# Extending the unsplit fp32 start-up groups of the CIN kernel from three to five, with matching waits on the scalar and tensor engines

A Trainium2 kernel in raw Bass, reviewed for correctness before it was run.

## The reference

~~~python
import numpy as np
import jax
import jax.numpy as jnp
def _softmax(x, axis=-1):
    return jax.nn.softmax(x, axis=axis)
def _gelu(x):
    return jax.nn.gelu(x, approximate=True)
def _silu(x):
    return jax.nn.silu(x)
def _sigmoid(x):
    return jax.nn.sigmoid(x)
def _layernorm(x, axis=-1, eps=1e-05):
    m = jnp.mean(x, axis=axis, keepdims=True)
    v = jnp.var(x, axis=axis, keepdims=True)
    return (x - m) / jnp.sqrt(v + eps)
def _scatter_add(tgt, idx, src, axis=0):
    return tgt.at[idx].add(src)
def _segment_sum(src, seg, n):
    return jax.ops.segment_sum(src, seg, n)
kernel_name = 'mk_rec_standalone_d1_rec_r8_cf6735'
def setup_inputs(seed: int=0):
    np.random.seed(seed)
    _w = jnp.asarray
    def _rec_inputs():
        import jax
        import jax.numpy as jnp
        _rk = jax.random.key(seed)
        r_sparse_embed = -0.000928989 + 1.00043 * jax.random.normal(jax.random.fold_in(_rk, 1), (512, 32, 16), jnp.float32)
        return r_sparse_embed
    r_sparse_embed = _rec_inputs()
    def _L0_rec_setup():
        import jax, jax.numpy as jnp
        import numpy as np
        NUM_FIELD = 32
        EMBED_DIM = 16
        BATCH = 256
        def _cin(x0, conv_params, split_flags):
            B, _, D = x0.shape
            x = x0
            results = []
            for (W, b), split in zip(conv_params, split_flags):
                h = x.shape[1]
                z = jnp.einsum('bhd,bmd->bhmd', x, x0).reshape(B, h * x0.shape[1], D)
                xk = jax.nn.relu(jnp.einsum('oc,bcd->bod', W, z) + b[None, :, None])
                if split:
                    half = xk.shape[1] // 2
                    x, xk = (xk[:, :half], xk[:, half:])
                else:
                    x = xk
                results.append(xk)
            return jnp.sum(jnp.concatenate(results, axis=1), axis=2)
        key = jax.random.key(seed)
        ks = jax.random.split(key, 6)
        def xavier(k, shape):
            fan_in, fan_out = (shape[1], shape[0])
            lim = np.sqrt(6.0 / (fan_in + fan_out))
            return jax.random.uniform(k, shape, jnp.float32, -lim, lim)
        sparse_embed = jax.random.normal(ks[0], (BATCH, NUM_FIELD, EMBED_DIM), jnp.float32)
        W1 = xavier(ks[1], (128, NUM_FIELD * 32))
        W2 = xavier(ks[2], (128, NUM_FIELD * 64))
        W3 = xavier(ks[3], (128, NUM_FIELD * 64))
        Wo = jax.random.normal(ks[4], (1, 256), jnp.float32) * np.sqrt(2.0 / (256 + 1))
        return {'sparse_embed': sparse_embed, 'W1': W1, 'b1': jnp.zeros((128,), jnp.float32), 'W2': W2, 'b2': jnp.zeros((128,), jnp.float32), 'W3': W3, 'b3': jnp.zeros((128,), jnp.float32), 'Wo': Wo, 'bo': jnp.zeros((1,), jnp.float32)}
    _L0_rec_all = _L0_rec_setup()
    _L0_rec_in = {k: v for k, v in _L0_rec_all.items() if k in ('W1', 'b1', 'W2', 'b2', 'W3', 'b3', 'Wo', 'bo')}
    del _L0_rec_all
    return {'r_sparse_embed': r_sparse_embed, 'L0_rec_W1': _L0_rec_in['W1'], 'L0_rec_b1': _L0_rec_in['b1'], 'L0_rec_W2': _L0_rec_in['W2'], 'L0_rec_b2': _L0_rec_in['b2'], 'L0_rec_W3': _L0_rec_in['W3'], 'L0_rec_b3': _L0_rec_in['b3'], 'L0_rec_Wo': _L0_rec_in['Wo'], 'L0_rec_bo': _L0_rec_in['bo']}
def reference(r_sparse_embed, L0_rec_W1, L0_rec_b1, L0_rec_W2, L0_rec_b2, L0_rec_W3, L0_rec_b3, L0_rec_Wo, L0_rec_bo):
    import jax
    import jax.numpy as jnp
    def _L0_rec_ref(sparse_embed, W1, b1, W2, b2, W3, b3, Wo, bo):
        import jax, jax.numpy as jnp
        import numpy as np
        NUM_FIELD = 32
        EMBED_DIM = 16
        BATCH = 256
        def _cin(x0, conv_params, split_flags):
            B, _, D = x0.shape
            x = x0
            results = []
            for (W, b), split in zip(conv_params, split_flags):
                h = x.shape[1]
                z = jnp.einsum('bhd,bmd->bhmd', x, x0).reshape(B, h * x0.shape[1], D)
                xk = jax.nn.relu(jnp.einsum('oc,bcd->bod', W, z) + b[None, :, None])
                if split:
                    half = xk.shape[1] // 2
                    x, xk = (xk[:, :half], xk[:, half:])
                else:
                    x = xk
                results.append(xk)
            return jnp.sum(jnp.concatenate(results, axis=1), axis=2)
        pooled = _cin(sparse_embed, [(W1, b1), (W2, b2), (W3, b3)], [True, True, False])
        return pooled @ Wo.T + bo
    y = _L0_rec_ref(r_sparse_embed, L0_rec_W1, L0_rec_b1, L0_rec_W2, L0_rec_b2, L0_rec_W3, L0_rec_b3, L0_rec_Wo, L0_rec_bo)
    return y
_drawn_inputs = setup_inputs
def setup_inputs(seed=0):
    import zlib
    import numpy as np
    out = dict(_drawn_inputs(seed))
    spreads = {'L0_rec_b1': (0.0, 0.1), 'L0_rec_b2': (0.0, 0.1), 'L0_rec_b3': (0.0, 0.1)}
    factors = {}
    for name, (base, spread) in spreads.items():
        noise = np.random.default_rng([zlib.crc32(name.encode()), seed]).standard_normal(out[name].shape)
        drawn = base * np.exp(spread * noise) if base else spread * noise
        out[name] = jnp.asarray(drawn.astype(out[name].dtype))
    for name, factor in factors.items():
        out[name] = (out[name] * factor).astype(out[name].dtype)
    return out
~~~

## The kernel before

This version passed the check below.

~~~python
from contextlib import ExitStack
import concourse.bass as bass
from concourse import mybir
F32 = mybir.dt.float32
F32R = mybir.dt.float32r
ALU = mybir.AluOpType
ACT = mybir.ActivationFunctionType
AX_X = mybir.AxisListType.X
P = 128
Q = 32
D = 16
BATCH = 512
N = BATCH * D
CH = 512
NCHUNK = N // CH
SAMPLES = CH // D
EARLY = BATCH - SAMPLES
HALF = 64
X_HALF = {1: slice(0, HALF), 2: slice(HALF, P)}
RESULTS = {1: slice(HALF, P), 2: slice(0, HALF), 3: slice(0, P)}
GT = 4
RING = 3
SPLIT = {1: (2,), 2: (3, 3, 3, 3), 3: (3, 3, 3, 3)}
BY_DVE = {1: (1,), 2: (1, 0, 1, 0), 3: (1, 0, 1, 0)}
ZX_BANK = {0: 1, 1: 0, 3: 1, 5: 0, 7: 1}
X_TILE = {1: 2, 2: 3, 3: 3}
POOL_TILE = {1: 3, 2: 1, 3: 1}
QUARTER = {1: 1, 2: 0, 3: 0}
ROWS = 2 * Q
PARTS = 3
ZT = 4
GROUPS = {layer: len(s) for layer, s in SPLIT.items()}
PER_ITER = sum(GROUPS.values())
DVE_PER_ITER = sum(n for by_dve in BY_DVE.values() for n in by_dve)
FIRST = {1: 0, 2: GROUPS[1], 3: GROUPS[1] + GROUPS[2]}
NATIVE_GROUPS = 3
NATIVE_CUT = 2
BSLOTS = 3
XSLOTS = 2
NAT1 = GT - SPLIT[1][0]
XT = GT + 2
XQ = GT
XREP = GT + 1
LOOP = (4, NCHUNK - 2)
LAYERS = {1: (2, 1, 3), 2: (3, 1, 2)}
DIRECT = {2: (1, 1), 3: (1, 0)}
HALVED = 3
def tile_places(layer):
    native = [(g, t) for g, s in enumerate(SPLIT[layer]) for t in range(GT - s)]
    split = [(g, t) for g, s in enumerate(SPLIT[layer]) for t in range(GT - s, GT)]
    return native, split
def split_part(layer, part):
    if layer == 1:
        return slice(0, sum(SPLIT[1]))
    middle = sum(SPLIT[layer][:GROUPS[layer] // 2])
    return (slice(0, middle), slice(middle, sum(SPLIT[layer])))[part]
def layers_of(i):
    return [layer for layer in in_order(i) if exists(i - layer + 1)]
def in_order(i):
    return LAYERS.get(i, (1, 2, 3)) if isinstance(i, int) else (1, 2, 3)
def positions(i):
    return [FIRST[layer] + g for layer in in_order(i) for g in range(GROUPS[layer])]
def groups_before(i):
    if isinstance(i, int) and (i < 2 or i > NCHUNK):
        return sum(GROUPS[layer] for k in range(i) for layer in layers_of(k))
    return i * PER_ITER + (sum(GROUPS[layer] for k in range(2) for layer in layers_of(k)) - 2 * PER_ITER)
def dve_tiles_before(i):
    if isinstance(i, int) and (i < 2 or i > NCHUNK):
        return sum(by_dve for k in range(i) for *_, by_dve in dve_tiles(k))
    return i * DVE_PER_ITER + (sum(by_dve for k in range(2) for *_, by_dve in dve_tiles(k)) - 2 * DVE_PER_ITER)
def dve_tiles(i):
    order = [(layer, g) for layer in layers_of(i) for g in range(GROUPS[layer])]
    return [(layer, g, 0 if is_native(groups_before(i) + k) else BY_DVE[layer][g])
            for k, (layer, g) in enumerate(order)]
def groups_through(layer, c):
    i = c + layer - 1
    if isinstance(i, int):
        here = layers_of(i)
        return groups_before(i) + sum(GROUPS[k] for k in here[:here.index(layer) + 1])
    return groups_before(i) + FIRST[layer] + GROUPS[layer]
def is_native(q):
    return isinstance(q, int) and q < NATIVE_GROUPS
def i_is(i, number):
    return isinstance(i, int) and i == number
def exists(chunk):
    return not isinstance(chunk, int) or 0 <= chunk < NCHUNK
def steps(i):
    found, q, e = [], groups_before(i), dve_tiles_before(i)
    for layer, g, by_dve in dve_tiles(i):
        found.append((FIRST[layer] + g, layer, g, q + len(found), e))
        e = e + by_dve
    return found
def parts_of(layer, g):
    by_dve = BY_DVE[layer][g]
    return GT - SPLIT[layer][g], GT + QUARTER[layer] - by_dve, by_dve
def slot_of(i, k):
    return (groups_before(i) + k) % RING if isinstance(i, int) else k % RING
assert groups_before(2) % RING == 0 and PER_ITER % RING == 0
def iterate(engine, body, last):
    for i in range(LOOP[0]):
        body(i)
    with engine.Fori(LOOP[0], LOOP[1]) as i:
        body(i)
    for i in range(LOOP[1], last + 1):
        body(i)
def cin_kernel(nc, xt, pick, w1, w2, w3, cols, bo, out):
    with ExitStack() as ctx:
        def sb(name, shape, dt=F32):
            return ctx.enter_context(nc.sbuf_tensor(name, shape, dt))
        def sem(name):
            return ctx.enter_context(nc.semaphore(name))
        nat = {layer: len(tile_places(layer)[0]) for layer in (1, 2, 3)}
        spl = {layer: len(tile_places(layer)[1]) for layer in (1, 2, 3)}
        w1_sb = sb("w1_sb", [P, 2 * GT + 2, P])
        w_raw = {1: sb("w1_sum", [P, GT * GROUPS[1], P]), 2: sb("w2_raw", [P, GT * GROUPS[2], P]),
                 3: sb("w3_raw", [P, GT * GROUPS[3], P])}
        wh = {layer: sb(f"w{layer}_high", [P, spl[layer], P], F32R) for layer in (1, 2, 3)}
        wl = {layer: sb(f"w{layer}_low", [P, spl[layer], P], F32R) for layer in (1, 2, 3)}
        wq_raw = w1_sb[:, 2 * GT:, :]
        wq = sb("wq", [P, 2, P], F32R)
        cols_sb = sb("cols_sb", [P, 5])
        bo_sb = sb("bo_sb", [1, 1])
        shifted = sb("shifted", [P, XSLOTS * XT * CH])
        b_fac = sb("b_fac", [P, BSLOTS * 8 * CH])
        z = sb("z", [P, RING, ZT, CH])
        zh = sb("zh", [P, RING, PARTS, CH], F32R)
        zl = sb("zl", [P, RING, PARTS, CH], F32R)
        x_out = {layer: sb(f"x{layer}_sb", [P, CH]) for layer in (1, 2)}
        results12 = sb("results12", [P, CH])
        results3 = sb("results3", [P, CH])
        a_rep = {2: sb("a2_rep", [P, 2, CH]), 3: sb("a3_rep", [P, 2, CH])}
        z_fifth = results3
        pick_sb = w_raw[3][0:Q, 0:2 * GT, :]
        pooled12 = sb("pooled12", [P, BATCH + SAMPLES])
        pooled3 = sb("pooled3", [P, BATCH])
        terms = sb("terms", [P, EARLY])
        ones = sb("ones", [P, 1])
        out_sb = sb("out_sb", [1, BATCH])
        def psum(name, shape):
            return ctx.enter_context(nc.psum_tensor(name, shape, F32))
        x_ps = psum("x_ps", [P, CH])
        a_ps = psum("a_ps", [P, 2, CH])
        zx_ps = psum("zx_ps", [P, 2, CH])
        y_ps = {layer: psum(f"y{layer}_ps", [P, CH]) for layer in (1, 2, 3)}
        w1_loaded = sem("w1_loaded")
        w1_rest_loaded = sem("w1_rest_loaded")
        w_loaded = {2: (sem("w2_loaded"), sem("w2_rest_loaded")),
                    3: (sem("w3_loaded"), sem("w3_rest_loaded"))}
        cols_loaded = sem("cols_loaded")
        bo_loaded = sem("bo_loaded")
        w1_summed = sem("w1_summed")
        w1_rest_summed = sem("w1_rest_summed")
        w_rounded = {layer: sem(f"w{layer}_rounded") for layer in (1, 2, 3)}
        w_split = {layer: sem(f"w{layer}_split") for layer in (1, 2, 3)}
        wq_rounded = sem("wq_rounded")
        wq_made = sem("wq_made")
        x0_loaded = sem("x0_loaded")
        x_loaded = sem("x_loaded")
        fields_loaded = sem("fields_loaded")
        pick_loaded = sem("pick_loaded")
        b0_picked = sem("b0_picked")
        b0_made = sem("b0_made")
        b_half_loaded = {c: (sem(f"b{c}_loaded"), sem(f"b{c}_rest_loaded")) for c in range(1, HALVED)}
        b_loaded = sem("b_loaded")
        x_in_psum = sem("x_in_psum")
        a_spread = {2: (sem("a2_0_spread"), sem("a2_1_spread")),
                    3: (sem("a3_0_spread"), sem("a3_1_spread"))}
        a_in_psum = {2: (sem("a2_0_in_psum"), sem("a2_1_in_psum")),
                     3: (sem("a3_0_in_psum"), sem("a3_1_in_psum"))}
        z_native_ready = sem("z_native_ready")
        z_ready = sem("z_ready")
        zh_ready = sem("zh_ready")
        zl_ready = sem("zl_ready")
        zx_ready = sem("zx_ready")
        zxh_ready = sem("zxh_ready")
        zxl_ready = sem("zxl_ready")
        pick_banks = (zx_ps[:, 0, :], zx_ps[:, 1, :], x_ps[:], y_ps[3][:])
        z_fifth_ready = sem("z_fifth_ready")
        group_used = sem("group_used")
        x_ready = {layer: sem(f"x{layer}_ready") for layer in (1, 2)}
        results_ready = {layer: sem(f"results{layer}_ready") for layer in (1, 2, 3)}
        pooled12_done = sem("pooled12_done")
        pooled3_done = sem("pooled3_done")
        zeros_set = sem("zeros_set")
        ones_set = sem("ones_set")
        terms_made = sem("terms_made")
        last_begun = sem("last_begun")
        out_summed = sem("out_summed")
        out_ready = sem("out_ready")
        out_stored = sem("out_stored")
        LAST = (NCHUNK - 1) * ROWS * CH
        X_DMAS, B_DMAS, A_DMAS = 8, 4, (2, 3)
        def bank(layer, c):
            return y_ps[2] if layer == 3 and i_is(c, NCHUNK - 1) else y_ps[layer]
        block = ctx.enter_context(nc.Block())
        @block.sync
        def _(sp):
            def rows_of(c, first, partitions, tiles):
                run = bass.AP(xt.tensor, first * CH, partitions + tiles[:-1] + [[1, LAST + tiles[-1][1]]])
                n = bass.ds(c * (ROWS * CH), tiles[-1][1])
                return run[:, n] if len(tiles) == 1 else run[:, :, n]
            def load_x(c):
                if not isinstance(c, int) or c > 1:
                    sp.wait_ge(x_loaded, (c - 1) * (16 * X_DMAS))
                place = (c % XSLOTS) * (XT * CH)
                loaded = x0_loaded if i_is(c, 0) else x_loaded
                for r in range(P // Q):
                    sp.dma_start(shifted[Q * r:Q * r + Q, bass.ds(place, GT * CH)],
                                 rows_of(c, GT * r, [[CH, Q]], [[1, GT * CH]])).then_inc(loaded, 16)
                    if r > 0 or not i_is(c, 0):
                        load_ends(c, r, place, loaded)
            def load_ends(c, r, place, loaded):
                ends = shifted[Q * r:Q * r + Q, bass.ds(place + XQ * CH, 2 * CH)].rearrange("p (t n) -> p t n", t=2)
                sp.dma_start(ends, rows_of(c, Q // 2, [[CH, Q]], [[Q // 2 * CH, 2], [1, CH]])).then_inc(loaded, 16)
            def load_b(c, parts=None):
                if not isinstance(c, int) or c > HALVED:
                    sp.wait_ge(b_loaded, (c - HALVED) * (16 * B_DMAS))
                if not isinstance(c, int) or c >= BSLOTS:
                    sp.wait_ge(z_native_ready, groups_before(c))
                for j, end, loaded in parts or ((0, 8, b_loaded),):
                    size = (end - j) * CH
                    dst = b_fac[:, bass.ds((c % BSLOTS) * (8 * CH) + j * CH, size)]
                    for m in range(4):
                        sp.dma_start(dst[Q * m:Q * m + Q], rows_of(c, 8 * m + j, [[0, Q]], [[1, size]])
                                     ).then_inc(loaded, 16)
            def spread(layer, c, halves=(0, 1)):
                sp.wait_ge(x_ready[layer], c + 1)
                top = X_HALF[layer].start
                for k, to, rows, count in ((0, 0, 0, 2), (0, 2, 0, 2), (1, 1, 0, 2), (1, 3, 0, 1), (1, 0, 1, 1)):
                    if k in halves:
                        sp.dma_start(a_rep[layer + 1][Q * to:Q * (to + count), k, :],
                                     x_out[layer][top + Q * rows:top + Q * (rows + count), :]
                                     ).then_inc(a_spread[layer + 1][k], 16)
            def load_w(layer, w, part):
                middle = nat[layer] + split_part(layer, 0).stop
                tiles = slice(0, middle) if part == 0 else slice(middle, GT * GROUPS[layer])
                sp.dma_start(w_raw[layer][:, tiles, :], w[:, tiles, :]).then_inc(w_loaded[layer][part], 16)
            def load_b_half(c, j):
                load_b(c, ((4 * j, 4 * j + 4, b_half_loaded[c][j]),))
            load_ends(0, 0, 0, fields_loaded)
            sp.dma_start(pick_sb, pick).then_inc(pick_loaded, 16)
            load_x(0)
            sp.dma_start(w1_sb[:, 0:2 * NAT1], w1[:, 0:2 * NAT1]).then_inc(w1_loaded, 16)
            sp.dma_start(w1_sb[:, 2 * NAT1:], w1[:, 2 * NAT1:]).then_inc(w1_rest_loaded, 16)
            sp.dma_start(cols_sb[:], cols).then_inc(cols_loaded, 16)
            load_w(2, w2, 0)
            load_w(2, w2, 1)
            load_x(1)
            sp.wait_ge(b0_picked, 2 * GT)
            load_w(3, w3, 0)
            load_w(3, w3, 1)
            sp.wait_ge(x_ready[1], 1)
            load_x(2)
            load_b_half(1, 0)
            load_b_half(1, 1)
            spread(2, 0, (1,))
            load_b_half(2, 0)
            spread(1, 1)
            load_b_half(2, 1)
            load_x(3)
            sp.dma_start(bo_sb[:], bo).then_inc(bo_loaded, 16)
            def body(i):
                if i_is(i, 0) or i_is(i, 1):
                    return
                if exists(i):
                    spread(1, i)
                if exists(i + 2):
                    load_x(i + 2)
                if exists(i - 1):
                    spread(2, i - 1)
                if exists(i + 1):
                    load_b(i + 1)
            iterate(sp, body, NCHUNK)
            sp.wait_ge(out_ready, 2)
            sp.dma_start(out.rearrange("b o -> o b"), out_sb[:]).then_inc(out_stored, 16)
            sp.wait_ge(out_stored, 16)
        @block.scalar
        def _(act):
            def x_to_psum(c):
                act.wait_ge(x_loaded, c * (16 * X_DMAS))
                nc.scalar.activation(x_ps[:], shifted[:, bass.ds((c % XSLOTS) * (XT * CH) + XREP * CH, CH)], ACT.Copy
                                     ).then_inc(x_in_psum, 1)
            def a_to_psum(layer, half, c):
                if isinstance(c, int) and c < DIRECT[layer][half]:
                    act.wait_ge(x_ready[layer - 1], c + 1)
                    top = X_HALF[layer - 1].start
                    size = (HALF, Q)[half]
                    for to, row in (((0, 0), (HALF, 0)), ((Q, 0), (2 * Q, Q), (3 * Q, 0), (0, Q)))[half]:
                        copy = nc.scalar.activation(a_ps[to:to + size, half, :],
                                                    x_out[layer - 1][top + row:top + row + size, :], ACT.Copy)
                    copy.then_inc(a_in_psum[layer][half], 1)
                    return
                act.wait_ge(a_spread[layer][half], (c + 1 - DIRECT[layer][half]) * (16 * A_DMAS[half]))
                nc.scalar.activation(a_ps[:, half, :], a_rep[layer][:, half, :], ACT.Copy
                                     ).then_inc(a_in_psum[layer][half], 1)
            def x_to_sbuf(layer, c):
                act.wait_ge(group_used, groups_through(layer, c))
                if i_is(c, 0) and layer == 1:
                    act.wait_ge(cols_loaded, 16)
                x = X_HALF[layer]
                for half in range(2):
                    if isinstance(c, int) and 0 < c <= DIRECT[layer + 1][half]:
                        act.wait_ge(a_in_psum[layer + 1][half], c)
                nc.scalar.activation(x_out[layer][x, :], bank(layer, c)[x, :], ACT.Relu,
                                     bias=cols_sb[x, layer - 1:layer]).then_inc(x_ready[layer], 1)
            def results_to_sbuf(layer, c):
                results, rows = (results12, results12, results3)[layer - 1], RESULTS[layer]
                if layer == 2:
                    act.wait_ge(pooled12_done, c + 1)
                elif not isinstance(c, int) or c > 0:
                    act.wait_ge(pooled12_done if layer == 1 else pooled3_done, c)
                nc.scalar.activation(results[rows, :], bank(layer, c)[rows, :], ACT.Relu,
                                     bias=cols_sb[rows, layer - 1:layer]).then_inc(results_ready[layer], 1)
            def y_to_sbuf(layer, c):
                if layer < 3:
                    x_to_sbuf(layer, c)
                else:
                    act.wait_ge(group_used, groups_through(layer, c))
                results_to_sbuf(layer, c)
            def b_from_psum(half):
                for j in range(GT * half, GT * half + GT):
                    act.wait_ge(b0_picked, j + 1)
                    nc.scalar.activation(b_fac[:, j * CH:(j + 1) * CH], pick_banks[j % GT], ACT.Copy
                                         ).then_inc(b0_made, 1)
            def round_w(layer, part):
                if layer > 1:
                    act.wait_ge(w_loaded[layer][part], 16)
                tiles = split_part(layer, part)
                nc.scalar.activation(wh[layer][:, tiles, :], w_raw[layer][:, nat[layer]:, :][:, tiles, :], ACT.Copy
                                     ).then_inc(w_rounded[layer], 1)
            b_from_psum(0)
            act.wait_ge(w1_rest_summed, 1)
            nc.scalar.activation(wq[:], wq_raw, ACT.Copy).then_inc(wq_rounded, 1)
            round_w(1, 0)
            round_w(2, 0)
            round_w(2, 1)
            def body(i):
                here = {step[0]: (step, k) for k, step in enumerate(steps(i))}
                for pos in positions(i):
                    if pos in here and not is_native(here[pos][0][3]):
                        (pos, layer, g, q, e), k = here[pos]
                        slot, (native, end, by_dve) = slot_of(i, k), parts_of(layer, g)
                        act.wait_ge(z_ready, q + 1)
                        nc.scalar.activation(zh[:, slot, 0:end - native, :], z[:, slot, native:end, :], ACT.Copy
                                             ).then_inc(zh_ready, 1)
                        if by_dve:
                            act.wait_ge(zx_ready, e + 1)
                            nc.scalar.activation(zh[:, slot, end - native, :], zx_ps[:, ZX_BANK[pos], :], ACT.Copy
                                                 ).then_inc(zxh_ready, 1)
                    if i_is(i, 0):
                        if pos == 0:
                            x_to_sbuf(1, 0)
                            a_to_psum(2, 0, 0)
                            b_from_psum(1)
                            a_to_psum(2, 1, 0)
                            results_to_sbuf(1, 0)
                        continue
                    if i_is(i, 1):
                        if pos == 3:
                            round_w(3, 0)
                        if pos == 4:
                            x_to_psum(1)
                            round_w(3, 1)
                        if pos == 0:
                            x_to_sbuf(2, 0)
                            a_to_psum(3, 0, 0)
                        continue
                    if i_is(i, 2):
                        if pos == 6:
                            a_to_psum(3, 1, 0)
                            results_to_sbuf(2, 0)
                            y_to_sbuf(1, 1)
                        if pos == 7:
                            a_to_psum(2, 0, 1)
                            x_to_psum(2)
                        if pos == 0:
                            a_to_psum(2, 1, 1)
                        if pos == 2:
                            y_to_sbuf(1, 2)
                        if pos == 4:
                            a_to_psum(2, 0, 2)
                            x_to_psum(3)
                        continue
                    if pos == 0 and i_is(i, NCHUNK):
                        act.wait_ge(z_native_ready, groups_before(i))
                    if pos == 0 and exists(i - 1):
                        a_to_psum(2, 1, i - 1)
                    if pos == 1 and i_is(i, 3):
                        y_to_sbuf(2, 1)
                    if pos == 3 and exists(i - 2):
                        a_to_psum(3, 0, i - 2)
                    if pos == 5 and exists(i - 2):
                        a_to_psum(3, 1, i - 2)
                    if pos == (6 if i_is(i, NCHUNK + 1) else 3) and exists(i - 3):
                        y_to_sbuf(3, i - 3)
                    if pos == 4 and exists(i):
                        y_to_sbuf(1, i)
                    if pos == 5 and exists(i + 1):
                        x_to_psum(i + 1)
                    if pos == 7 and exists(i):
                        a_to_psum(2, 0, i)
                    if pos == (6 if i_is(i, NCHUNK) else 7) and exists(i - 1):
                        y_to_sbuf(2, i - 1)
            iterate(act, body, NCHUNK + 2)
        @block.gpsimd
        def _(pool):
            nc.gpsimd.memset(ones[:], 1.0).then_inc(ones_set, 1)
            nc.gpsimd.memset(pooled3[:], 0.0).then_inc(zeros_set, 1)
            pool.wait_ge(w1_rest_loaded, 16)
            nc.gpsimd.tensor_tensor(w_raw[1][:, NAT1:, :], w1_sb[:, 2 * NAT1:GT + NAT1, :],
                                    w1_sb[:, GT + NAT1:2 * GT, :], ALU.add).then_inc(w1_rest_summed, 1)
            def split_w(layer, part):
                pool.wait_ge(w_rounded[layer], part + 1)
                tiles = split_part(layer, part)
                nc.gpsimd.tensor_tensor(wl[layer][:, tiles, :], w_raw[layer][:, nat[layer]:, :][:, tiles, :],
                                        wh[layer][:, tiles, :].bitcast(F32), ALU.subtract).then_inc(w_split[layer], 1)
            split_w(2, 0)
            split_w(2, 1)
            def body(i):
                for k, (pos, layer, g, q, e) in enumerate(steps(i)):
                    if is_native(q):
                        continue
                    if i_is(i, 1) and pos == 4:
                        split_w(3, 0)
                    if i_is(i, 2) and pos == 5:
                        split_w(3, 1)
                    slot, (native, end, by_dve) = slot_of(i, k), parts_of(layer, g)
                    pool.wait_ge(zh_ready, q - NATIVE_GROUPS + 1)
                    nc.gpsimd.tensor_tensor(zl[:, slot, 0:end - native, :], z[:, slot, native:end, :],
                                            zh[:, slot, 0:end - native, :].bitcast(F32), ALU.subtract
                                            ).then_inc(zl_ready, 1)
            iterate(pool, body, NCHUNK + 1)
        @block.vector
        def _(dve):
            def pool_dims(results, pooled, rows, block):
                return nc.vector.tensor_reduce(pooled[rows, bass.ds(block * SAMPLES, SAMPLES)],
                                               results[rows, :].rearrange("p (b d) -> p b d", d=D),
                                               AX_X, ALU.add)
            def pool12(i):
                if exists(i):
                    dve.wait_ge(results_ready[1], i + 1)
                if exists(i - 1):
                    dve.wait_ge(results_ready[2], i)
                rows = RESULTS[1] if i_is(i, 0) else RESULTS[2] if i_is(i, NCHUNK) else slice(0, P)
                pool_dims(results12, pooled12, rows, i).then_inc(pooled12_done, 1)
            def early_samples():
                dve.wait_ge(cols_loaded, 16)
                dve.wait_ge(pooled3_done, NCHUNK - 1)
                nc.vector.tensor_scalar(terms[:], pooled3[:, 0:EARLY], cols_sb[:, 4:5], None, ALU.mult
                                        ).then_inc(terms_made, 1)
                dve.wait_ge(pooled12_done, NCHUNK + 1)
                dve.wait_ge(terms_made, 1)
                for rows, first in ((RESULTS[1], 0), (RESULTS[2], SAMPLES)):
                    nc.vector.scalar_tensor_tensor(terms[rows, :], pooled12[rows, first:first + EARLY],
                                                   cols_sb[rows, 3:4], terms[rows, :], ALU.mult, ALU.add
                                                   ).then_inc(terms_made, 1)
            def pool3(c):
                dve.wait_ge(results_ready[3], c + 1)
                pool_dims(results3, pooled3, RESULTS[3], c).then_inc(pooled3_done, 1)
            def multiply(dst, factor, others):
                return nc.vector.tensor_tensor(dst, factor.unsqueeze(1).to_broadcast(list(dst.shape)), others,
                                               ALU.mult)
            def product(i, step, k):
                pos, layer, g, q, e = step
                c, slot, (native, end, by_dve) = i - (layer - 1), slot_of(i, k), parts_of(layer, g)
                if layer == 1:
                    others = shifted[:, bass.ds((c % XSLOTS) * (XT * CH), XT * CH)
                                     ].rearrange("p (t n) -> p t n", t=XT)
                    if is_native(q):
                        factor = others[:, XREP, :]
                        dve.wait_ge(fields_loaded, 16)
                        dve.wait_ge(x0_loaded, 16 * (X_DMAS - 1))
                    else:
                        factor = x_ps[:]
                        dve.wait_ge(x_in_psum, c)
                        dve.wait_ge(x_loaded, c * (16 * X_DMAS))
                else:
                    half, j = divmod(g, GROUPS[layer] // 2)
                    others = b_fac[:, bass.ds((c % BSLOTS) * (8 * CH) + GT * j * CH, GT * CH)
                                   ].rearrange("p (j n) -> p j n", j=GT)
                    if layer == 2 and i_is(c, 0):
                        dve.wait_ge(b0_made, GT * (j + 1))
                    elif layer == 2 and isinstance(c, int) and c < HALVED:
                        dve.wait_ge(b_half_loaded[c][j], 16 * B_DMAS)
                    elif layer == 2 and g == 0:
                        dve.wait_ge(b_loaded, (c - HALVED + 1) * (16 * B_DMAS))
                    factor = a_ps[:, half, :]
                    dve.wait_ge(a_in_psum[layer][half], c + 1)
                if not isinstance(q, int) or q >= RING:
                    dve.wait_ge(group_used, q - (RING - 1))
                if is_native(q):
                    multiply(z[:, slot, 0:NATIVE_CUT, :], factor, others[:, 0:NATIVE_CUT, :]
                             ).then_inc(z_native_ready, 1)
                    if i_is(i, 0):
                        dve.wait_ge(w1_loaded, 16)
                        nc.vector.tensor_tensor(w_raw[1][:, 0:NAT1, :], w1_sb[:, 0:NAT1, :],
                                                w1_sb[:, NAT1:2 * NAT1, :], ALU.add).then_inc(w1_summed, 1)
                    multiply(z[:, slot, NATIVE_CUT:, :], factor, others[:, NATIVE_CUT:GT, :]).then_inc(z_ready, 1)
                    if layer == 1:
                        multiply(z_fifth[:].unsqueeze(1), factor, others[:, XQ:XQ + 1, :]).then_inc(z_fifth_ready, 1)
                    return
                pool = POOL_TILE[layer] if by_dve else native
                multiply(z[:, slot, native:end, :], factor, others[:, pool:pool + end - native, :]).then_inc(z_ready, 1)
                if by_dve:
                    done = e - 1 if pos == 1 else e
                    if not isinstance(e, int) or done > 0:
                        dve.wait_ge(zxl_ready, done)
                    bank = ZX_BANK[pos]
                    multiply(zx_ps[:, bank:bank + 1, :], factor, others[:, X_TILE[layer]:X_TILE[layer] + 1, :]
                             ).then_inc(zx_ready, 1)
                multiply(z[:, slot, 0:native, :], factor, others[:, 0:native, :]).then_inc(z_native_ready, 1)
            def subtract(i, step, k):
                pos, layer, g, q, e = step
                slot, (native, end, by_dve) = slot_of(i, k), parts_of(layer, g)
                dve.wait_ge(zxh_ready, e + 1)
                nc.vector.tensor_tensor(zl[:, slot, end - native, :], zx_ps[:, ZX_BANK[pos], :],
                                        zh[:, slot, end - native, :].bitcast(F32), ALU.subtract
                                        ).then_inc(zxl_ready, 1)
            def body(i):
                here = {s[0]: (s, k) for k, s in enumerate(steps(i))}
                before = None
                for pos in positions(i):
                    if pos in here:
                        product(i, *here[pos])
                    if before in here and before in ZX_BANK and not is_native(here[before][0][3]):
                        subtract(i, *here[before])
                    before = pos
                    if i_is(i, 0):
                        if pos == 0:
                            dve.wait_ge(wq_rounded, 1)
                            nc.vector.tensor_tensor(wq[Q:2 * Q, 0, :], wq_raw[Q:2 * Q, 0, :],
                                                    wq[Q:2 * Q, 0, :].bitcast(F32), ALU.subtract).then_inc(wq_made, 1)
                            dve.wait_ge(w_rounded[1], 1)
                            nc.vector.tensor_tensor(wl[1][:], w_raw[1][:, nat[1]:, :], wh[1][:].bitcast(F32),
                                                    ALU.subtract).then_inc(w_split[1], 1)
                        continue
                    if i_is(i, 1):
                        if pos == 4:
                            pool12(0)
                        if pos == 0:
                            subtract(i, *here[0])
                            break
                        continue
                    if i_is(i, 2):
                        if pos == 8:
                            pool12(1)
                        continue
                    if pos == (4 if i_is(i, 3) else 1) and exists(i - 2):
                        pool12(i - 1)
                    if pos == (7 if i_is(i, NCHUNK + 1) else 5) and exists(i - 3):
                        pool3(i - 3)
                    if pos == 8 and i_is(i, NCHUNK + 1):
                        early_samples()
            iterate(dve, body, NCHUNK + 2)
            dve.wait_ge(out_summed, 1)
            dve.wait_ge(bo_loaded, 16)
            nc.vector.tensor_scalar(out_sb[:, 0:EARLY], y_ps[1][0:1, 0:EARLY], bo_sb[0:1, 0:1], None, ALU.add
                                    ).then_inc(out_ready, 1)
            dve.wait_ge(out_summed, 2)
            nc.vector.tensor_scalar(out_sb[:, EARLY:], y_ps[3][0:1, 0:SAMPLES], bo_sb[0:1, 0:1], None, ALU.add
                                    ).then_inc(out_ready, 1)
        @block.tensor
        def _(pe):
            def dot(column, rows, part, first, start=False, stop=False):
                return nc.tensor.matmul(y_ps[3][0:1, 0:SAMPLES], cols_sb[rows, column:column + 1],
                                        part[rows, first:first + SAMPLES], start=start, stop=stop)
            def pick_b(half):
                for j in range(GT * half, GT * half + GT):
                    if half:
                        pe.wait_ge(b0_made, j - GT + 1)
                    nc.tensor.matmul(pick_banks[j % GT], pick_sb[:, j, :], shifted[0:Q, XREP * CH:(XREP + 1) * CH],
                                     start=True, stop=True).then_inc(b0_picked, 1)
            pe.wait_ge(zeros_set, 1)
            for _ in range(2):
                nc.tensor.matmul(y_ps[2][:], pooled3[:, 0:P], pooled3[:], start=True, stop=True)
            pe.wait_ge(fields_loaded, 16)
            pe.wait_ge(pick_loaded, 16)
            pick_b(0)
            def body(i):
                if i_is(i, 1):
                    pick_b(1)
                for k, (pos, layer, g, q, e) in enumerate(steps(i)):
                    c, slot, (native, end, by_dve) = i - (layer - 1), slot_of(i, k), parts_of(layer, g)
                    y = bank(layer, c)[:]
                    if g == 0 and layer == 3 and i_is(c, NCHUNK - 1):
                        pe.wait_ge(results_ready[2], NCHUNK)
                    elif g == 0 and (not isinstance(c, int) or c > 0):
                        pe.wait_ge(results_ready[layer], c)
                    natives, splits = tile_places(layer)
                    if is_native(q):
                        if layer == 1:
                            pe.wait_ge(w1_summed, 1)
                        else:
                            pe.wait_ge(w_loaded[layer][0], 16)
                        pe.wait_ge(z_native_ready, q + 1)
                        for t in range(GT):
                            if t == NATIVE_CUT:
                                if layer == 1:
                                    pe.wait_ge(w1_rest_summed, 1)
                                pe.wait_ge(z_ready, q + 1)
                            weights = w_raw[layer][:, (natives + splits).index((g, t)), :]
                            mm = nc.tensor.matmul(y, weights, z[:, slot, t, :], start=(g == 0 and t == 0), stop=False)
                        if layer == 1:
                            pe.wait_ge(z_fifth_ready, c + 1)
                            mm = nc.tensor.matmul(y, wq_raw[:, 1, :], z_fifth[:], start=False, stop=True)
                        mm.then_inc(group_used, 1)
                        continue
                    if i_is(i, 1) and layer == 1:
                        pe.wait_ge(w_split[1], 1)
                        pe.wait_ge(wq_made, 1)
                    if layer == 2 and i_is(i, 1) and g == 2:
                        pe.wait_ge(w_split[2], 2)
                    if layer == 3 and i_is(i, 2) and g in (0, 2):
                        pe.wait_ge(w_split[3], g // 2 + 1)
                    by_pool = end - native - QUARTER[layer]
                    pool = POOL_TILE[layer] if by_dve else native
                    places = [(t, splits.index((g, pool + t))) for t in range(by_pool)]
                    x_part = end - native
                    x_weights = splits.index((g, X_TILE[layer])) if by_dve else None
                    pe.wait_ge(zh_ready, q - NATIVE_GROUPS + 1)
                    for t, w in places:
                        nc.tensor.matmul(y, wh[layer][:, w, :], zh[:, slot, t, :],
                                         start=(g == 0 and t == 0), stop=False)
                        nc.tensor.matmul(y, wl[layer][:, w, :], zh[:, slot, t, :], start=False, stop=False)
                    if layer == 1:
                        nc.tensor.matmul(y, wq[:, 0, :], zh[:, slot, by_pool, :], start=False, stop=False)
                    if by_dve:
                        pe.wait_ge(zxh_ready, e + 1)
                        for weights in (wh, wl):
                            nc.tensor.matmul(y, weights[layer][:, x_weights, :], zh[:, slot, x_part, :],
                                             start=False, stop=False)
                    pe.wait_ge(z_native_ready, q + 1)
                    for t in range(native):
                        nc.tensor.matmul(y, w_raw[layer][:, natives.index((g, t)), :], z[:, slot, t, :],
                                         start=False, stop=False)
                    last = g == GROUPS[layer] - 1
                    pe.wait_ge(zl_ready, q - NATIVE_GROUPS + 1)
                    for t, w in places:
                        end_here = last and not by_dve and not QUARTER[layer] and t == by_pool - 1
                        mm = nc.tensor.matmul(y, wh[layer][:, w, :], zl[:, slot, t, :], start=False, stop=end_here)
                    if layer == 1:
                        mm = nc.tensor.matmul(y, wq[:, 1, :], zl[:, slot, by_pool, :], start=False,
                                              stop=(last and not by_dve))
                    if by_dve:
                        pe.wait_ge(zxl_ready, e + 1)
                        mm = nc.tensor.matmul(y, wh[layer][:, x_weights, :], zl[:, slot, x_part, :],
                                              start=False, stop=last)
                    mm.then_inc(group_used, 1)
            iterate(pe, body, NCHUNK + 1)
            pe.wait_ge(pooled12_done, NCHUNK + 1)
            pe.wait_ge(results_ready[3], NCHUNK - 1)
            dot(3, RESULTS[1], pooled12, EARLY, start=True).then_inc(last_begun, 1)
            pe.wait_ge(ones_set, 1)
            pe.wait_ge(terms_made, 3)
            nc.tensor.matmul(y_ps[1][0:1, 0:EARLY], ones[:], terms[:], start=True, stop=True).then_inc(out_summed, 1)
            pe.wait_ge(last_begun, 1)
            dot(3, RESULTS[2], pooled12, EARLY + SAMPLES)
            pe.wait_ge(pooled3_done, NCHUNK)
            dot(4, RESULTS[3], pooled3, EARLY, stop=True).then_inc(out_summed, 1)
def tiles_on_host(w, layer):
    native, split = tile_places(layer)
    return w[:, [g * GT + t for g, t in native + split], :]
def kernel(r_sparse_embed, L0_rec_W1, L0_rec_b1, L0_rec_W2, L0_rec_b2, L0_rec_W3, L0_rec_b3,
           L0_rec_Wo, L0_rec_bo):
    import numpy as np
    import concourse.bacc as bacc
    from concourse.bass_utils import run_bass_kernel_spmd as run
    x = np.asarray(r_sparse_embed).reshape(NCHUNK, SAMPLES, Q, D).transpose(0, 2, 1, 3).reshape(NCHUNK, Q, CH)
    roll = np.r_[HALF:P, 0:HALF]
    W1 = np.asarray(L0_rec_W1).reshape(P, Q, Q)
    h = np.arange(Q)[None, :, None]
    shift = (np.arange(4)[None, None, :] + 4 * np.arange(4)[:, None, None])
    w1a = W1[:, h, (h + shift) % Q].transpose(1, 2, 3, 0).reshape(P, 4, P)
    w1b = W1[:, (h + shift) % Q, h].transpose(1, 2, 3, 0).reshape(P, 4, P)
    k = np.arange(Q)
    w1q = np.stack([np.tile(W1[:, k, (k + Q // 2) % Q].T, (4, 1))] * 2, axis=1)
    w1b[:Q, 0], w1q[2 * Q:, 0], w1q[Q:, 1] = 0, 0, 0
    def blocks(W, layer):
        w = np.asarray(W).reshape(P, 2, Q, 4, 8).transpose(3, 2, 1, 4, 0)
        w = np.stack([w[m][:, ::-1] if m % 2 else w[m] for m in range(4)])
        return tiles_on_host(w.reshape(P, 16, P), layer)
    Wo = np.asarray(L0_rec_Wo)[0]
    arrays = {
        "xt": np.concatenate([x, x], axis=1),
        "pick": np.repeat(np.eye(Q, dtype=x.dtype).reshape(Q, 4, 8).transpose(0, 2, 1), Q, axis=2),
        "w1": np.concatenate([w1a[:, :NAT1], w1b[:, :NAT1], w1a[:, NAT1:], w1b[:, NAT1:], w1q], axis=1),
        "w2": blocks(np.asarray(L0_rec_W2)[roll], 2), "w3": blocks(L0_rec_W3, 3),
        "cols": np.stack([np.asarray(L0_rec_b1), np.asarray(L0_rec_b2)[roll], np.asarray(L0_rec_b3),
                          Wo[:P][roll], Wo[P:]], axis=1),
        "bo": np.asarray(L0_rec_bo).reshape(1, 1),
    }
    arrays = {f"{n}_dram": np.ascontiguousarray(a) for n, a in arrays.items()}
    nc = bacc.Bacc("TRN2", target_bir_lowering=False, num_devices=1)
    args = [nc.dram_tensor(n, a.shape, F32, kind="ExternalInput").ap() for n, a in arrays.items()]
    args.append(nc.dram_tensor("out_dram", (BATCH, 1), F32, kind="ExternalOutput").ap())
    cin_kernel(nc, *args)
    return run(nc, [arrays], core_ids=[0]).results[0]["out_dram"]
~~~

## The change

The first groups of the pipeline multiply in plain fp32, so they need no rounding into high and low parts and the pipeline starts sooner. The change raises `NATIVE_GROUPS` from 3 to 5, so all four layer-2 groups of chunk 0 take that path. The tensor engine then waits for the second half of the raw layer-2 weights where it needs them, closes the accumulation on the last native tile, and waits for the split layer-2 weights one iteration later. A wait on `b0_made` replaces an ordering that ACT used to get from its `z_ready` waits.

~~~diff
--- before.py
+++ after.py
@@ -32,9 +32,9 @@
 GROUPS = {layer: len(s) for layer, s in SPLIT.items()}
 PER_ITER = sum(GROUPS.values())
 DVE_PER_ITER = sum(n for by_dve in BY_DVE.values() for n in by_dve)
 FIRST = {1: 0, 2: GROUPS[1], 3: GROUPS[1] + GROUPS[2]}
-NATIVE_GROUPS = 3
+NATIVE_GROUPS = 5
 NATIVE_CUT = 2
 BSLOTS = 3
 XSLOTS = 2
 NAT1 = GT - SPLIT[1][0]
@@ -358,8 +358,9 @@
                     if i_is(i, 1):
                         if pos == 3:
                             round_w(3, 0)
                         if pos == 4:
+                            act.wait_ge(b0_made, 2 * GT)
                             x_to_psum(1)
                             round_w(3, 1)
                         if pos == 0:
                             x_to_sbuf(2, 0)
@@ -590,26 +591,27 @@
                     if is_native(q):
                         if layer == 1:
                             pe.wait_ge(w1_summed, 1)
                         else:
-                            pe.wait_ge(w_loaded[layer][0], 16)
+                            pe.wait_ge(w_loaded[layer][g // 2], 16)
                         pe.wait_ge(z_native_ready, q + 1)
                         for t in range(GT):
                             if t == NATIVE_CUT:
                                 if layer == 1:
                                     pe.wait_ge(w1_rest_summed, 1)
                                 pe.wait_ge(z_ready, q + 1)
                             weights = w_raw[layer][:, (natives + splits).index((g, t)), :]
-                            mm = nc.tensor.matmul(y, weights, z[:, slot, t, :], start=(g == 0 and t == 0), stop=False)
+                            mm = nc.tensor.matmul(y, weights, z[:, slot, t, :], start=(g == 0 and t == 0),
+                                                  stop=(layer == 2 and g == GROUPS[2] - 1 and t == GT - 1))
                         if layer == 1:
                             pe.wait_ge(z_fifth_ready, c + 1)
                             mm = nc.tensor.matmul(y, wq_raw[:, 1, :], z_fifth[:], start=False, stop=True)
                         mm.then_inc(group_used, 1)
                         continue
                     if i_is(i, 1) and layer == 1:
                         pe.wait_ge(w_split[1], 1)
                         pe.wait_ge(wq_made, 1)
-                    if layer == 2 and i_is(i, 1) and g == 2:
+                    if layer == 2 and i_is(i, 2) and g == 0:
                         pe.wait_ge(w_split[2], 2)
                     if layer == 3 and i_is(i, 2) and g in (0, 2):
                         pe.wait_ge(w_split[3], g // 2 + 1)
                     by_pool = end - native - QUARTER[layer]
~~~

## The check

The check is the build for the chip, then a run in the instruction-level simulator with its race detector on. The run must end, and the outputs must be finite and agree with the reference within bounds. The ways it can end:

A. it passes
B. a data race: two accesses to the same memory (SBUF, PSUM or DRAM) that nothing orders, a PSUM bank conflict among them
C. a semaphore race: a wait that different increments can meet, or an increment or clear that is not ordered with a wait and can change what the wait sees
D. deadlock or hang: instructions wait on each other for ever, whether the build finds the cycle, the simulator stops, or the run times out
E. NaN or inf turns up in an output or on the way
F. wrong values: finite, but they differ from the reference by more than the check allows
G. a read of memory that was never written or still holds another tile's data, or an access out of bounds
H. the build refuses the kernel: no space, an operand or instruction that the hardware rules do not allow, or a check of the builder such as low-precision accumulation
I. the chip stops the program with an error

## The review, before the run

**Numbering.** Trip 0 holds q=0 (layer 1, chunk 0). Trip 1 uses order (2,1,3): positions 1,2,3,4 are q=1..4 (layer 2, chunk 0), then position 0 is q=5 (layer 1, chunk 1). Trip 2 starts with layer 3, chunk 0, at positions 5..8, q=6..9. The native groups were q=0..2 and are now q=0..4.

**Counts found safe.**
- `zh_ready` and `zl_ready` are waited at `q - NATIVE_GROUPS + 1`. The first split group is q=5, waiting for 1, and the first increment comes from q=5.
- Trip 1 now has one DVE tile, so `dve_tiles_before(2)` = 10 + (1 − 10) = 1. Trip 2 has e=1,2,2,3,3,4,5,5 and ends at 6, equal to 5·3 − 9.
- `zx_ps` bank 1 is first written by DVE at q=5. DVE has already waited for `b0_made` 8 at g=1, so ACT's pick reads are over.
- Ring: q=3 waits for `group_used` 1 and q=4 for 2.

**Safe edits.**
- `w_loaded[layer][g // 2]`: part 0 ends at tile 4+6=10 and holds all native tiles plus the split tiles of g=0,1. Groups 2 and 3 need part 1 as well, and part 0 was awaited earlier.
- `stop` now falls on layer 2, g=3, t=3, the last matmul of that sum.
- `w_split[2]` is first needed by layer 2, chunk 1, in trip 2 at g=0, where the wait now stands.
- `act.wait_ge(b0_made, 2 * GT)` orders `x_to_psum(1)` after ACT's own read of `x_ps`.
- `a_ps` half 0 is rewritten only after `x_to_sbuf(2, 0)` has waited for `group_used` 5, which follows every DVE read for q≤4.
- `b_fac` slot 0 is reloaded after `z_native_ready` 15. The later native multiplies are covered through `group_used`.

**Least trusted: the GpSimd body, which the change leaves alone.** It reads:

`if is_native(q): continue`
`if i_is(i, 1) and pos == 4: split_w(3, 0)`
`if i_is(i, 2) and pos == 5: split_w(3, 1)`

Position 4 of trip 1 is q=4. With three native groups it passed the `continue`, and `split_w(3, 0)` ran there. With five, `is_native(4)` is true, so the `continue` comes first. No other call makes part 0, so `split_w(3, 0)` is never emitted.

**Consequences.**
- ACT still runs `round_w(3, 0)` and `round_w(3, 1)`, so `w_rounded[3]` reaches 2.
- In trip 2 GpSimd runs `split_w(3, 1)`, writes `wl[3]` tiles 6..11 and raises `w_split[3]` to 1. That is its final value.
- PE, layer 3, g=0, waits for `w_split[3]` ≥ 1. The increment meant for part 1 satisfies it. PE then multiplies by `wl[3]` tiles 0 and 1, which nobody has written; the simulator supplies NaN. Group 1 also uses part-0 tiles.
- PE, g=2, waits for `w_split[3]` ≥ 2. No increment remains, so PE stops with `group_used` at 8 (q=0..7).
- DVE at q=10 waits for `group_used` 8 and gets it. At q=11 it needs 9 and stops. ACT then waits for `z_ready`, GpSimd for `zh_ready`, and SP for `x_ready`. The kernel cannot finish.

Two symptoms therefore come from one lost instruction. The unwritten weights are read first, in g=0. If the simulator stops at NaN in a matmul, that is what it reports. If it lets NaN flow through PSUM, the report is the hang at g=2, before ACT would evacuate `y_ps[3]` in trip 3. The hang is certain if execution gets that far.

No earlier unordered pair turned up. The hoisted ACT work in trip 1 writes `wh[3]` for the first time, after `w_loaded[3]`. The repair is to move the two `split_w(3, ...)` tests above the `continue`.

Chances: A 0.01, B 0.03, C 0.01, D 0.43, E 0.28, F 0.01, G 0.21, H 0.01, I 0.01.

Forecast: D

## The result

The version read memory that it had not written, or went out of bounds.

~~~text
RuntimeError: Attempt to read data for sbuf tensor w3_low (id: 15) accessed memory that's uninitialized
~~~

## The repair

A later version passed the same check. Against the failing version:

~~~diff
--- before.py
+++ after.py
@@ -419,12 +419,11 @@
             split_w(2, 1)
             def body(i):
                 for k, (pos, layer, g, q, e) in enumerate(steps(i)):
-                    if is_native(q):
-                        continue
                     if i_is(i, 1) and pos == 4:
                         split_w(3, 0)
-                    if i_is(i, 2) and pos == 5:
                         split_w(3, 1)
+                    if is_native(q):
+                        continue
                     slot, (native, end, by_dve) = slot_of(i, k), parts_of(layer, g)
                     pool.wait_ge(zh_ready, q - NATIVE_GROUPS + 1)
                     nc.gpsimd.tensor_tensor(zl[:, slot, 0:end - native, :], z[:, slot, native:end, :],
~~~

## Why

**Fault.** The GpSimd body tests for native groups before it tests for the two weight splits:

`if is_native(q):`
`continue`
`if i_is(i, 1) and pos == 4:`
`split_w(3, 0)`

Trip 0 holds q=0. Trip 1 runs layer 2 then layer 1, so positions 1, 2, 3, 4, 0 are q=1 to 5. Position 4 of trip 1 is therefore q=4. With `NATIVE_GROUPS = 3`, q=4 was not native and the call was emitted. With `NATIVE_GROUPS = 5` it is native, so `continue` skips it. No other line calls `split_w(3, 0)`, and the instruction that writes tiles 0 to 5 of `wl[3]` (the tensor `w3_low`) vanishes from the program.

**How the message comes about.**
- In trip 1, ACT still emits `round_w(3, 0)` and `round_w(3, 1)`, so `w_rounded[3]` reaches 2.
- In trip 2, layer 3 comes first and position 5 is q=6, which is not native. GpSimd runs `split_w(3, 1)`, writes tiles 6 to 11, and raises `w_split[3]` to 1.
- PE at q=6 (layer 3, g=0) waits with `pe.wait_ge(w_split[3], g // 2 + 1)`, which needs 1. The increment meant for part 1 satisfies it.
- The first low-weight matmul of that group takes `wl[layer][:, w, :]` with w=0, which was never written. PE matmuls are the only readers of `wl[3]`, and this one is first in code order. The tool stops there: "sbuf tensor w3_low (id: 15) accessed memory that's uninitialized".

The same group would also have read tiles 1 and 2, the latter through `x_weights`.

**Second symptom.** `w_split[3]` ends at 1, while PE at g=2 needs 2. GpSimd's only remaining call precedes its work for q=6, and PE's wait is at q=8, so nothing later could raise the count. PE would wait there for ever. By these counts the run stopped at g=0, so this hang was not seen.

**Repair.** The cure is placing `continue` after the split test, so the call at trip 1, position 4 no longer depends on whether q=4 is native. Part 0 is written first and raises the semaphore to 1, then part 1 raises it to 2. Each PE wait again stands for the part it was meant for. This is a real cure: every tile of `wl[3]` now has a writer that PE waits for.

Dropping `if i_is(i, 2) and pos == 5:` moves `split_w(3, 1)` from trip 2 to trip 1. By the counts above it is not needed, since that test was reached at q=6. Keeping it in trip 2, with only the first test moved above `continue`, should pass too (not run).

The repair leaves every line of the original change in place: `NATIVE_GROUPS = 5`, the `w_loaded` index, the `stop` condition, the moved `w_split[2]` wait and the `b0_made` wait. The repaired version passed with them, so none had to be undone.

**Not settled.** The message names the tensor but no instruction or tile; those come from counting.

## On a chip

Yes, by the code: PE's wait for `w_split[3]` to reach 2 has no second increment, so the kernel would hang after using unwritten weights, and the output DMA behind `out_ready` would never be issued. The Trainium skill, in its page on debugging hangs, lists unsatisfiable semaphore waits among the causes of a hang. No chip run is shown.

## The review in hindsight

The review named the cause exactly: `is_native(4)` skips `split_w(3, 0)`, PE's first wait is met by the increment for part 1, and `wl[3]` is read unwritten. It then chose D, giving G 0.21.

The step that went wrong was "the simulator supplies NaN", followed by weighing whether NaN is stopped at the matmul or flows through PSUM to the hang. That left out the simplest outcome, that the read of unwritten bytes is refused as such. The review had already written "The unwritten weights are read first, in g=0". The question was how the version fails first, and g=0 comes before the stop at g=2 in PE's order, so the read should have outranked the hang. Its words "The hang is certain if execution gets that far" put the doubt in the right place, and E and G together got 0.49, but neither outcome of the read alone was put above D.

A small omission: g=0 also reads tile 2 of `wl[3]` through `x_weights`, besides tiles 0 and 1.

The repair it proposed, moving the tests above `continue`, matches the part of the real repair that cures the fault.

## What to carry to other kernels

When a constant decides which loop steps take a shortcut, list every side job attached to those steps on every engine, and check whether an early `continue` now skips it. For a semaphore that counts parts, check which part each increment stands for: after one producer disappears, a later part's increment can satisfy the wait for the earlier part. When one missing instruction causes both an unwritten read and a missing count, follow the consumer in code order and see which it reaches first; here the simulator refused the read before the hang could occur.
